# A change to a kernel

A Trainium2 kernel in raw Bass. Each change is traced through the code before it is run; then its result is given, and at the end why.

## The inputs

From the reference program:

~~~python
kernel_name = 'mk_vit_tower_d1_tok_img1024_r4_2ecd1b'
~~~

The reference program's inputs, by name, type and shape:

~~~text
x: float32 [32, 96, 96, 3]
L0_tok_W_proj: float32 [256, 768]
L0_tok_b_proj: float32 [256]
L0_tok_pos_emb: float32 [36, 256]
L0_attn_Wq: float32 [256, 256]
L0_attn_Wk: float32 [256, 256]
L0_attn_Wv: float32 [256, 256]
L0_attn_Wo: float32 [256, 256]
L0_ffn_gate_w: float32 [8, 256]
L0_ffn_w1: float32 [8, 256, 704]
L0_ffn_w2: float32 [8, 704, 256]
L0_ffn_w3: float32 [8, 256, 704]
L0_ffn_sw1: float32 [256, 384]
L0_ffn_sw2: float32 [384, 256]
L0_ffn_sw3: float32 [256, 384]
~~~

## The kernel

This version passes the check below. Parts that the changes do not touch are left out, as marked.

~~~python
from contextlib import ExitStack
import concourse.bass as bass
from concourse import mybir
F32 = mybir.dt.float32
F16 = mybir.dt.float16
I32 = mybir.dt.int32
U32 = mybir.dt.uint32
ALU = mybir.AluOpType
ACT = mybir.ActivationFunctionType
AX = mybir.AxisListType
P = 128
IMAGES, SIDE, CH, PATCH = 32, 96, 3, 16
PER_SIDE = SIDE // PATCH
SEQ = PER_SIDE * PER_SIDE
TOK = IMAGES * SEQ
D = 256
DC = D // P
PD = PATCH * PATCH * CH
PDC = PD // P
RUN = PATCH * CH
TILES = TOK // P
HEADS, HD = 16, 16
VW = 32
GIMG = 3
GT = GIMG * SEQ
GROUPS = -(-IMAGES // GIMG)
GPAD = GROUPS * GT
E, HID, SHID = 8, 704, 384
HALF = HID // 2
HC = -(-HID // P)
HLAST = HID - (HC - 1) * P
SHC = SHID // P
BLOCKS = (2 * TOK + E * (P - 1)) // P
SLOTS = BLOCKS * P
W1, W3, W2, WEXP = 0, DC * HID, 2 * DC * HID, 2 * DC * HID + HC * D
ROW = D + E + 1
SW = 2 * DC * SHID + SHC * D
STAGE = 3 * D
LATE_CHUNKS = ((), (0,), (1, 2), (3, 4), (5, 6), (7, 8), (9, 10), (11,), ())
WS, XS, HS = 256.0, 256.0, 16.0
PS, AS = 64.0, 64.0
QSCALE = HD ** -0.5 * AS / (XS * WS)
LN_EPS = 1e-5
ATT_EPS = 1e-6
def vit_moe(nc, x, w_proj, b_proj, pos_emb, wq, wk, wv, wo, gate_w, w1, w2, w3, sw1, sw2, sw3, out):
    ctx = ExitStack()
    with ctx:
        def sb(name, shape, dt=F32):
            return ctx.enter_context(nc.sbuf_tensor(name, shape, dt))
        def sem(name):
            return ctx.enter_context(nc.semaphore(name))
        slots_x = nc.dram_tensor("slots_x", [SLOTS, ROW], F32, kind="Internal").ap()
        acc = nc.dram_tensor("acc", [TOK + P, D], F32, kind="Internal").ap()
# ... lines 54 to 73 left out
        hres = sb("hres", [P, TILES, D])
        xh2 = sb("xh2", [P, TILES, ROW])
        ob = sb("ob", [P, 3 * PD])
        pxT = ob[:, 0:2 * PD].bitcast(F16).rearrange("p (s h q) -> p s h q", s=2, h=2)
# ... lines 78 to 95 left out
        stage_late = fw[:, o - 2 * D - HC * P // 2:o - 2 * D - HC * P // 2 + STAGE]
        assert 3 * ROW >= STAGE and o - 2 * D - HC * P // 2 >= PDC * D + 4 * D
        assert o - 2 * D - HC * P // 2 + STAGE <= PDC * D + 7 * D
        ident = sb("ident", [P, P])
# ... lines 100 to 115 left out
        def over(n):
            v = ob[:, small[0]:small[0] + n]
            small[0] += n
            assert small[0] <= 3 * PD
            return v
        def te(n=TILES):
            return over(n * E).rearrange("p (t e) -> p t e", e=E)
# ... lines 123 to 136 left out
        onehot = over(BLOCKS * E).rearrange("p (b e) -> p b e", e=E)
        meta = sb("meta", [P, BLOCKS, E + 1])
        wts = sb("wts", [P, BLOCKS])
        slot = sb("slot", [P, 2, TILES], I32)
        blk = sb("blk", [P, BLOCKS], I32)
        bank = [ctx.enter_context(nc.psum_tensor(f"bank{i}", [P, 512], F32)) for i in range(8)]
        OP = (5, 6, 7)
        S = {}
        def s(name):
            if name not in S:
                S[name] = sem(name)
            return S[name]
        for n in ("wproj_in w_in gate_in bias_in pos_in px_in0 px_in1 px_in2 stage_in0 stage_in1 stage_in2 w_scaled w_hi w_lo zero_done "
                  "pool_step ident_s consts w_tr fw_hi fw_lo gateT_s px_tr px_hi px_lo h_mm h_res st ag sd rs xh x_tr x_hi x_lo "
                  "qk_mm qk_hi qk_lo v_mm v_ev s_mm sq a_rdy o_mm o_raw o_turn o_z o_r o_n oT_mm oT_hi oT_lo pad_z "
                  "op_mm op_res st2 ag2 sd2 rs2 xh2_s x2_tr x2_f x2_hi x2_lo lg_mm rt ex_s pre_mm sel_s slot_s blk_s "
                  "g_mm g_act g_mul g_tr g_hi g_lo y_mm y_add scat x_in0 x_in1 bx_tr bx_hi bx_lo bg0 bg1 ba0 ba1 bm meta_in "
                  "stage_z tok_i bh_tr bh_hi bh_lo by_mm by_ev acc_init acc_add out_s pb_add").split():
            s(n)
# ... lines 156 to 159 left out
        def load_patches(eng, G, W):
            for w in range(2):
                c = (2 * W + w) * RUN
                eng.dma_start(px[64 * w:64 * w + 64, W, :].rearrange("p (a r) -> p a r", a=PATCH),
                              xv[G, :, :, c:c + RUN]).then_inc(s(f"px_in{W}"), 16)
        def expert_chunk(e, c):
            if c < 4:
                w, k = (w1, w3)[c // 2], c % 2
                return c * HID, HID, [(P, 1, 0, HID, w[bass.ds(e, 1), k * P:(k + 1) * P, :].rearrange("e p n -> p e n"))]
            rows = w2[bass.ds(e, 1)]
            if c == 4:
                return W2, 3 * D, [(P, 3, 0, 3 * D, rows[:, 0:3 * P, :].rearrange("e (k p) n -> p (e k) n", p=P))]
            return W2 + 3 * D, 3 * D, [
                (P, 2, 0, 2 * D, rows[:, 3 * P:5 * P, :].rearrange("e (k p) n -> p (e k) n", p=P)),
                (HLAST, 1, 2 * D, 3 * D, rows[:, 5 * P:HID, :].rearrange("e p n -> p e n"))]
        def shared_chunk(c):
            if c < 2:
                return c * DC * SHID, DC * SHID, [(P, DC, 0, DC * SHID, (sw1, sw3)[c].rearrange("(k p) n -> p k n", p=P))]
            k0, k1 = ((0, 2), (2, 3))[c - 2]
            return (2 * DC * SHID + k0 * D, (k1 - k0) * D,
                    [(P, k1 - k0, 0, (k1 - k0) * D, sw2[k0 * P:k1 * P, :].rearrange("(k p) n -> p k n", p=P))])
        def arrived(e, c):
            late = (32, 16, 16)[c % 3] if isinstance(e, int) and e >= 6 else 0
            return e * 32 + c // 3 * 16 + 16 + late if c % 3 < 2 else e * 48 + c // 3 * 32 + 16 + late
        def staged(c, late):
            return (stage[:, 0], stage[:, 1], stage_late if late else stage_early)[c % 3]
        def is_late(e):
            return isinstance(e, int) and e >= 6
        def load_chunk(eng, c, late, pieces, split):
            if split is not None:
                eng.wait_ge(s("w_lo"), split)
            for parts, k, lo, hi, src in pieces:
                eng.dma_start(staged(c, late)[0:parts, lo:hi].rearrange("p (k n) -> p k n", k=k),
                              src).then_inc(s(f"stage_in{c % 3}"), 16)
        def load_expert_chunk(eng, e, c):
            split = e * 6 + c - 2 + (4 if is_late(e) else 0)
            if isinstance(e, int) and e == 0 and c < 3:
                split = None
            elif isinstance(e, int) and e == 6 and c < 3:
                split = (40, 38, 39)[c]
            load_chunk(eng, c, is_late(e), expert_chunk(e, c)[2], split)
        def split_hi(act, dst, size, c, late, count):
            act.wait_ge(s(f"stage_in{c % 3}"), count)
            nc.scalar.activation(dst, staged(c, late)[:, 0:size], ACT.Copy, scale=WS).then_inc(s("w_hi"), 1)
        def split_lo_pool(pool, dst, hi, size, c, n):
            pool.wait_ge(s("w_hi"), n + 1)
            nc.gpsimd.tensor_scalar(staged(c, True)[:, 0:size], staged(c, True)[:, 0:size], WS, None,
                                    ALU.mult).then_inc(s("w_scaled"), 1)
            pool.wait_ge(s("w_scaled"), n - 35)
            nc.gpsimd.tensor_tensor(dst, staged(c, True)[:, 0:size], hi, ALU.subtract).then_inc(s("w_lo"), 1)
        def split_lo(dve, dst, hi, size, c, late, n):
            dve.wait_ge(s("w_hi"), n + 1)
            nc.vector.scalar_tensor_tensor(dst, staged(c, late)[:, 0:size], WS, hi, ALU.mult, ALU.subtract).then_inc(s("w_lo"), 1)
        def expert_at(e, half, off, size):
            return experts[:, bass.ds(e * (2 * WEXP) + (half * WEXP + off), size)]
        def expert_hi(act, e, c):
            off, size, _ = expert_chunk(e, c)
            split_hi(act, expert_at(e, 0, off, size), size, c, is_late(e), arrived(e, c))
        def expert_lo(dve, e, c):
            off, size, _ = expert_chunk(e, c)
            split_lo(dve, expert_at(e, 1, off, size), expert_at(e, 0, off, size), size, c, is_late(e),
                     e * 6 + c + (4 if is_late(e) else 0))
        def shared_hi(act, c):
            off, size, _ = shared_chunk(c)
            split_hi(act, shared_w[:, 0, off:off + size], size, c, True,
                     (6 * 48 if c % 3 == 2 else 6 * 32) + 16 * (c // 3) + 16)
        def shared_lo(pool, c):
            off, size, _ = shared_chunk(c)
            split_lo_pool(pool, shared_w[:, 1, off:off + size], shared_w[:, 0, off:off + size], size, c, 36 + c)
        def x1_at(half, c, T):
            return x1T[:, half, c, 0:TOK].rearrange("p (j t w) -> p t w j", t=TILES, w=2)[:, T]
        def turned_o(c, nj):
            return bank[7][:, c * GT:(c + 1) * GT].rearrange("p (j q) -> p q j", j=6)[:, :, 0:nj]
        @block.sync
        def _(sp):
            for W in range(3):
                load_patches(sp, 0, W)
            for T in range(3, TILES):
                sp.wait_ge(s("px_tr"), T - 2)
                load_patches(sp, T // 3, T % 3)
            sp.wait_ge(s("stage_z"), 1)
            for c in range(6):
                load_expert_chunk(sp, 0, c)
            with sp.Fori(1, 5) as e:
                for c in range(6):
                    load_expert_chunk(sp, e, c)
            for c in range(6):
                load_expert_chunk(sp, 5, c)
            for c in range(4):
                if c == 2:
                    sp.wait_ge(s("v_mm"), GROUPS)
                load_chunk(sp, c, True, shared_chunk(c)[2], 34 + c)
            for e in range(6, 8):
                for c in range(6):
                    load_expert_chunk(sp, e, c)
            sp.wait_ge(s("scat"), 16 * 2 * TILES)
            sp.dma_start(meta[:, :, :], slots_x.rearrange("(b p) d -> p b d", p=P)[:, :, D:ROW]).then_inc(s("meta_in"), 16)
            def load(b, a):
                sp.dma_start(xblk[:, a, :], slots_x[bass.ds(b * P, P), 0:D]).then_inc(s(f"x_in{a}"), 16)
            load(0, 0)
            load(1, 1)
            with sp.Fori(0, (BLOCKS - 3) // 2) as i:
                for a in (0, 1):
                    sp.wait_ge(s("bx_tr"), 2 * i + a + 1)
                    load(2 * i + a + 2, a)
            sp.wait_ge(s("bx_tr"), BLOCKS - 2)
            load(BLOCKS - 1, 0)
            sp.wait_ge(s("acc_add"), 16 * BLOCKS)
            sp.dma_start(outv, acc[0:TOK, :]).then_inc(s("out_s"), 16)
            sp.wait_ge(s("out_s"), 16)
        @block.gpsimd
        def _(pool):
            n = [0]
            def step(ins):
                n[0] += 1
                ins.then_inc(s("pool_step"), 1)
                pool.wait_ge(s("pool_step"), n[0])
            step(nc.gpsimd.memset(ident[:, :], 0.0))
            nc.gpsimd.affine_select(out=ident[:, :], in_=ident[:, :], compare_op=ALU.not_equal, fill=1.0,
                                    base=0, pattern=[[-1, P]], channel_multiplier=1).then_inc(s("ident_s"), 1)
            for w in range(2):
                for b in range(2):
                    pool.dma_start(hres[64 * w + b:64 * w + 64:2, :, :],
                                   pos_emb[18 * b + w:18 * b + 18:2, :].unsqueeze(0).to_broadcast([32, TILES, D])
                                   ).then_inc(s("pos_in"), 16)
            nc.gpsimd.memset(tri[:, :], 1.0)
            nc.gpsimd.memset(ones[:, :], 1.0)
            nc.gpsimd.memset(one[:, :], 1.0)
            nc.gpsimd.memset(eps[:, :], LN_EPS)
            nc.gpsimd.memset(even[:, :], 0.0)
            nc.gpsimd.memset(odd[:, :], QSCALE)
            step(nc.gpsimd.memset(amask[:, :], 1.0))
            step(nc.gpsimd.affine_select(out=tri[:, :], in_=tri[:, :], compare_op=ALU.is_gt, fill=0.0,
                                         base=0, pattern=[[1, P]], channel_multiplier=-1))
            for r in range(4):
                step(nc.gpsimd.memset(even[32 * r:32 * r + HD, :], QSCALE))
                step(nc.gpsimd.memset(odd[32 * r:32 * r + HD, :], 0.0))
            step(nc.gpsimd.affine_select(out=amask[0:GT, :], in_=amask[0:GT, :], compare_op=ALU.is_ge, fill=0.0,
                                         base=0, pattern=[[1, GT]], channel_multiplier=-1))
            nc.gpsimd.affine_select(out=amask[0:GT, :].rearrange("p (i q) -> p i q", i=GIMG),
                                    in_=amask[0:GT, :].rearrange("p (i q) -> p i q", i=GIMG),
                                    compare_op=ALU.is_ge, fill=0.0, base=0,
                                    pattern=[[-SEQ, GIMG], [0, SEQ]], channel_multiplier=1).then_inc(s("consts"), 1)
            pool.wait_ge(s("consts"), 1)
            nc.gpsimd.memset(stage_early[HLAST:P, 2 * D:], 0.0).then_inc(s("stage_z"), 1)
            pool.wait_ge(s("stage_z"), 1)
            nc.gpsimd.memset(x1T[:, :, :, TOK:GPAD], 0.0).then_inc(s("pad_z"), 1)
            step(nc.gpsimd.memset(vaug[:, :, :, HD:VW], 0.0))
            nc.gpsimd.memset(vaug[:, :, :, HD:HD + 1], 1.0).then_inc(s("pad_z"), 1)
            for e in range(E):
                nc.gpsimd.memset(rank[:, e:e + 1], float(E - e))
            for t in range(TILES):
                nc.gpsimd.memset(thr[:, t:t + 1], float(P * t))
            for b in range(BLOCKS):
                nc.gpsimd.memset(bidx[:, b:b + 1], float(b))
            nc.gpsimd.iota(tokid[:, :], pattern=[[2, TILES]], base=0, channel_multiplier=18).then_inc(s("tok_i"), 1)
            pool.wait_ge(s("pos_in"), 16 * 4)
            pool.wait_ge(s("bias_in"), 16)
            for T in range(0, TILES, 3):
                nc.gpsimd.tensor_tensor(hres[:, T:T + 3, :], hres[:, T:T + 3, :],
                                        bias_b.unsqueeze(1).to_broadcast([P, 3, D]), ALU.add).then_inc(s("pb_add"), 1)
            pool.wait_ge(s("w_tr"), 6)
            step(nc.gpsimd.memset(xh2[:, 0:3, :], 0.0))
            step(nc.gpsimd.iota(xh2[:, 0:3, ROW - 1:ROW].bitcast(I32), pattern=[[0, 3], [0, 1]], base=TOK,
                                channel_multiplier=1))
            sv = slots_x.rearrange("(n p) d -> p n d", p=P)
            for i, a in enumerate(range(0, BLOCKS, 3)):
                k = min(3, BLOCKS - a)
                pool.wait_ge(s("s_mm"), 4 * (i + 1))
                pool.dma_start(sv[:, a:a + k, :], xh2[:, 0:k, :]).then_inc(s("zero_done"), 16)
            pool.dma_start(acc[TOK:TOK + P, :], xh2[:, 0, 0:D]).then_inc(s("zero_done"), 16)
            pool.wait_ge(s("w_lo"), 36)
            for c in range(4):
                shared_lo(pool, c)
            pool.wait_ge(s("slot_s"), 1)
            pool.wait_ge(s("zero_done"), 16 * (-(-BLOCKS // 3) + 1))
            for T in range(TILES):
                for k in range(2):
                    pool.indirect_dma_start(slots_x, bass.IndirectOffsetOnAxis(slot[:, k, T:T + 1], 0),
                                            xh2[:, T, :], None).then_inc(s("scat"), 16)
            pool.wait_ge(s("acc_init"), 32 * TILES)
            pool.wait_ge(s("meta_in"), 16)
            for b in range(BLOCKS):
                if b:
                    pool.wait_ge(s("acc_add"), 16 * b)
                pool.wait_ge(s("by_ev"), b + 1)
                pool.indirect_dma_start(acc, bass.IndirectOffsetOnAxis(meta[:, b, E:E + 1].bitcast(I32), 0),
                                        ysb[:, b % 2, :], None, compute_op=ALU.add).then_inc(s("acc_add"), 16)
        @block.scalar
        def _(act):
            act.dma_start(wproj_nat, w_proj.rearrange("(c p) d -> p c d", p=P)).then_inc(s("wproj_in"), 16)
            act.dma_start(bias_b, b_proj.unsqueeze(0).to_broadcast([P, D])).then_inc(s("bias_in"), 16)
            for m, w in enumerate((wq, wk, wv, wo)):
                act.dma_start(w_nat[:, m], w.rearrange("(c p) d -> p c d", p=P)).then_inc(s("w_in"), 16)
            act.dma_start(gnat, gate_w).then_inc(s("gate_in"), 16)
            act.wait_ge(s("w_tr"), 1)
# ... lines 356 to 358 left out
            def w_hi(m):
                act.wait_ge(s("w_tr"), m + 2)
                nc.scalar.activation(wT[:, 0, m], bank[7][:, :], ACT.Copy, scale=WS).then_inc(s("fw_hi"), 1)
            def px_hi(T):
                act.wait_ge(s("px_tr"), T + 1)
                b = 2 * (T % 2)
                nc.scalar.activation(pxT[:, T % 2, 0, 0:512], bank[b][:, :], ACT.Copy, scale=PS).then_inc(s("px_hi"), 1)
                nc.scalar.activation(pxT[:, T % 2, 0, 512:PD], bank[b + 1][:, 0:D], ACT.Copy, scale=PS).then_inc(s("px_hi"), 1)
            def x_hi(T):
                act.wait_ge(s("x_tr"), T + 1)
                for c in range(DC):
                    ins = nc.scalar.activation(x1_at(0, c, T), bank[6][:, c * P:(c + 1) * P].rearrange("p (w j) -> p w j", w=2),
                                               ACT.Copy, scale=XS)
                ins.then_inc(s("x_hi"), 1)
            def std_dev(T, sfx):
                act.wait_ge(s("ag" + sfx), T + 1)
                nc.scalar.activation(std[:, T:T + 1], mv[:, T, 1:2], ACT.Sqrt, bias=eps[:, :]).then_inc(s("sd" + sfx), 1)
# ... lines 376 to 391 left out
            def v_ev(g, a):
                act.wait_ge(s("v_mm"), g + 1)
                nc.scalar.activation(vaug[0:GT, a, :, 0:HD], bank[1][0:GT, 0:D].rearrange("p (h d) -> p h d", h=HEADS),
                                     ACT.Copy, scale=1 / (XS * WS)).then_inc(s("v_ev"), 1)
            def qk_hi(g, a):
                act.wait_ge(s("qk_mm"), g + 1)
                b = bank[0][:, 0:4 * GT].rearrange("p (m q) -> p m q", m=4)
                nc.scalar.activation(qk[:, a, 0, 0:2, :], b[:, 0:2, :], ACT.Copy, scale=even[:, :])
                nc.scalar.activation(qk[:, a, 0, 2:4, :], b[:, 0:2, :], ACT.Copy, scale=odd[:, :])
                nc.scalar.activation(qk[:, a, 0, 4:6, :], b[:, 2:4, :], ACT.Copy,
                                     scale=AS / (XS * WS)).then_inc(s("qk_hi"), 1)
            def squares(g, a):
                for r in range(4):
                    act.wait_ge(s("s_mm"), 4 * g + r + 1)
                    nc.scalar.activation(probs[0:GT, a, 4 * r:4 * r + 4, :],
                                         bank[2 + r][0:GT, 0:4 * GT].rearrange("p (h q) -> p h q", h=4),
                                         ACT.Square, bias=one[0:GT, :], scale=1 / (AS * AS)).then_inc(s("sq"), 1)
            def oT_hi(g, nj):
                act.wait_ge(s("oT_mm"), g + 1)
                for c in range(DC):
                    ins = nc.scalar.activation(oT[:, 0, c, :, bass.ds(6 * g, nj)], turned_o(c, nj), ACT.Copy, scale=AS)
                ins.then_inc(s("oT_hi"), 1)
            def o_evict(g):
                act.wait_ge(s("o_mm"), g + 1)
                if not (isinstance(g, int) and g == 0):
                    act.wait_ge(s("o_turn"), g)
                nc.scalar.copy(oraw, bank[6][:, 0:4 * GT].rearrange("p (i q) -> p i q", i=4)).then_inc(s("o_raw"), 1)
# ... lines 419 to 452 left out
            def x2_ev(T):
                act.wait_ge(s("x2_tr"), T + 1)
                if T >= 2:
                    act.wait_ge(s("lg_mm"), T - 1)
                b = bank[2 + T % 2][:, 0:D]
                nc.scalar.copy(x2f[:, T % 2].rearrange("p c q -> p (c q)"), b).then_inc(s("x2_f"), 1)
                nc.scalar.activation(x2T[:, T, 0].rearrange("p c q -> p (c q)"), b, ACT.Copy,
                                     scale=XS).then_inc(s("x2_hi"), 1)
# ... lines 461 to 470 left out
            def g_act(T):
                act.wait_ge(s("g_mm"), T + 1)
                if T:
                    act.wait_ge(s("g_mul"), T)
                nc.scalar.activation(gate[:, 0:SHID], bank[2 * (T % 2)][:, 0:SHID], ACT.Silu,
                                     scale=1 / (XS * WS)).then_inc(s("g_act"), 1)
            def g_hi(T):
                act.wait_ge(s("g_tr"), T + 1)
                nc.scalar.activation(shid[:, 0].rearrange("p c q -> p (c q)"), bank[6][:, 0:SHID],
                                     ACT.Copy, scale=HS).then_inc(s("g_hi"), 1)
            def acc_init(T):
                act.wait_ge(s("y_add"), T + 1)
                for w in range(2):
                    act.dma_start(accv[T, w], hres[64 * w:64 * w + 64, T, :]).then_inc(s("acc_init"), 16)
            def bx_hi(b):
                act.wait_ge(s("bx_tr"), b + 1)
                nc.scalar.activation(xT[:, 0].rearrange("p c q -> p (c q)"), bank[7][:, 0:D], ACT.Copy,
                                     scale=XS).then_inc(s("bx_hi"), 1)
# ... lines 489 to 500 left out
            def silu(b):
                for i in range(2):
                    act.wait_ge(s(f"bg{i}"), b + 1)
                    nc.scalar.activation(gate[:, i * HALF:(i + 1) * HALF], bank[2 * i][:, 0:HALF], ACT.Silu,
                                         scale=1 / (XS * WS)).then_inc(s(f"ba{i}"), 1)
            def h_hi(b):
                act.wait_ge(s("bh_tr"), b + 1)
                nc.scalar.activation(hidT[:, 0, 0:4, :].rearrange("p c q -> p (c q)"), bank[4][:, :], ACT.Copy,
                                     scale=HS).then_inc(s("bh_hi"), 1)
                nc.scalar.activation(hidT[:, 0, 4, :], bank[5][:, 0:P], ACT.Copy, scale=HS)
                nc.scalar.activation(hidT[0:HLAST, 0, 5, :], bank[5][0:HLAST, P:2 * P], ACT.Copy,
                                     scale=HS).then_inc(s("bh_hi"), 1)
# ... lines 513 to 519 left out
        def _(dve):
            v = nc.vector
            for i in range(3):
                dve.wait_ge(s("fw_hi"), i + 1)
                v.scalar_tensor_tensor(wprojT[:, 1, i * 512:(i + 1) * 512], bank[4 + i][:, :], WS,
                                       wprojT[:, 0, i * 512:(i + 1) * 512], ALU.mult, ALU.subtract).then_inc(s("fw_lo"), 1)
            def w_lo(m):
                dve.wait_ge(s("fw_hi"), m + 4)
                v.scalar_tensor_tensor(wT[:, 1, m], bank[7][:, :], WS, wT[:, 0, m], ALU.mult,
                                       ALU.subtract).then_inc(s("fw_lo"), 1)
            def px_lo(T, i):
                c0, c1 = ((0, 512), (512, PD))[i]
                b = bank[2 * (T % 2) + i]
                dve.wait_ge(s("px_hi"), 2 * T + i + 1)
                v.scalar_tensor_tensor(pxT[:, T % 2, 1, c0:c1], b[:, 0:c1 - c0], PS, pxT[:, T % 2, 0, c0:c1],
                                       ALU.mult, ALU.subtract).then_inc(s("px_lo"), 1)
            def ln_res(T, res, mm, psum, scale):
                dve.wait_ge(s(mm), T + 1)
                v.scalar_tensor_tensor(hres[:, T, :], psum, scale, hres[:, T, :], ALU.mult, ALU.add).then_inc(s(res), 1)
            def ln_stats(T, sfx, res):
                dve.wait_ge(s(res), T + 1)
                v.bn_stats(stats[:, T, :], hres[:, T, :]).then_inc(s("st" + sfx), 1)
            def ln_moments(T, sfx):
                dve.wait_ge(s("st" + sfx), T + 1)
                v.bn_aggr(mv[:, T, :], stats[:, T, :]).then_inc(s("ag" + sfx), 1)
            def ln_rstd(T, sfx):
                dve.wait_ge(s("sd" + sfx), T + 1)
                v.reciprocal(rstd[:, T:T + 1], std[:, T:T + 1]).then_inc(s("rs" + sfx), 1)
            def ln_apply(T, sfx, xh, dst):
                dve.wait_ge(s("rs" + sfx), T + 1)
                v.tensor_scalar(dst, hres[:, T, :], mv[:, T, 0:1], rstd[:, T:T + 1], ALU.subtract,
                                ALU.mult).then_inc(s(xh), 1)
            def x_lo(T, c):
                dve.wait_ge(s("x_hi"), T + 1)
                v.scalar_tensor_tensor(x1_at(1, c, T), bank[6][:, c * P:(c + 1) * P].rearrange("p (w j) -> p w j", w=2),
                                       XS, x1_at(0, c, T), ALU.mult, ALU.subtract).then_inc(s("x_lo"), 1)
# ... lines 556 to 558 left out
            def patch_res(T):
                if T % 3 == 0:
                    dve.wait_ge(s("pb_add"), T // 3 + 1)
                ln_res(T, "h_res", "h_mm", bank[4 + T % 2][:, 0:D], 1 / (PS * WS))
# ... lines 563 to 565 left out
            for T in range(TILES):
# ... lines 567 to 573 left out
                if T < 4:
                    w_lo(T)
                if T + 1 < TILES:
                    patch_res(T + 1)
# ... lines 578 to 584 left out
            def qk_lo(g, a):
                dve.wait_ge(s("qk_hi"), g + 1)
                b = bank[0][:, 0:4 * GT].rearrange("p (m q) -> p m q", m=4)
                for m, scale in enumerate((even[:, :], odd[:, :], AS / (XS * WS))):
                    ins = v.scalar_tensor_tensor(qk[:, a, 1, 2 * m:2 * m + 2, :], b[:, 2 * (m // 2):2 * (m // 2) + 2, :],
                                                 scale, qk[:, a, 0, 2 * m:2 * m + 2, :], ALU.mult, ALU.subtract)
                ins.then_inc(s("qk_lo"), 1)
            def oT_lo(g, nj):
                dve.wait_ge(s("oT_hi"), g + 1)
                for c in range(DC):
                    at = [oT[:, h, c, :, bass.ds(6 * g, nj)] for h in range(2)]
                    ins = v.scalar_tensor_tensor(at[1], turned_o(c, nj), AS, at[0], ALU.mult, ALU.subtract)
                ins.then_inc(s("oT_lo"), 1)
            def masked(g, a):
                for r in range(4):
                    dve.wait_ge(s("sq"), 4 * g + r + 1)
                    pr = probs[0:GT, a, 4 * r:4 * r + 4, :]
                    v.scalar_tensor_tensor(pr, pr, 1.0, amask[0:GT, :].unsqueeze(1).to_broadcast([GT, 4, GT]),
                                           ALU.add, ALU.mult).then_inc(s("a_rdy"), 1)
            def o_norm(g, a):
                dve.wait_ge(s("o_turn"), g + 1)
                ov = bank[7][0:GT, :].rearrange("p (h d) -> p h d", h=HEADS)
                v.tensor_scalar(zz[0:GT, a, :], ov[:, :, HD], 2 * ATT_EPS, None, ALU.add).then_inc(s("o_z"), 1)
                dve.wait_ge(s("o_z"), g + 1)
                v.reciprocal(rz[0:GT, a, :], zz[0:GT, a, :]).then_inc(s("o_r"), 1)
                dve.wait_ge(s("o_r"), g + 1)
                v.tensor_tensor(onorm[0:GT, a, :].rearrange("p (h d) -> p h d", h=HEADS), ov[:, :, 0:HD],
                                rz[0:GT, a, :].unsqueeze(2).to_broadcast([GT, HEADS, HD]), ALU.mult).then_inc(s("o_n"), 1)
# ... lines 613 to 645 left out
            dve.wait_ge(s("tok_i"), 2)
            def x2_lo(T):
                dve.wait_ge(s("x2_hi"), T + 1)
                v.scalar_tensor_tensor(x2T[:, T, 1].rearrange("p c q -> p (c q)"), bank[2 + T % 2][:, 0:D], XS,
                                       x2T[:, T, 0].rearrange("p c q -> p (c q)"), ALU.mult,
                                       ALU.subtract).then_inc(s("x2_lo"), 1)
            def attended_res(T):
                ln_res(T, "op_res", "op_mm", bank[OP[T % 3]][:, 0:D], 1 / (AS * WS))
# ... lines 654 to 656 left out
            for T in range(TILES):
# ... lines 658 to 663 left out
                if T:
                    x2_lo(T - 1)
                if T + 1 < TILES:
                    ln_moments(T + 1, "2")
                if T < 2:
                    expert_lo(dve, 5, 4 + T)
            x2_lo(TILES - 1)
            n = [0]
            def step(ins):
                n[0] += 1
                ins.then_inc(s("rt"), 1)
                dve.wait_ge(s("rt"), n[0])
            def bc(col):
                return col.unsqueeze(2).to_broadcast([P, TILES, E])
# ... lines 678 to 681 left out
                step(v.tensor_reduce(lmax, lg, AX.X, ALU.max))
                step(v.tensor_tensor(ldiff, lg, bc(lmax), ALU.subtract))
                dve.wait_ge(s("ex_s"), 1)
                step(v.tensor_reduce(esum, ex, AX.X, ALU.add))
                step(v.reciprocal(rsum, esum))
                step(v.tensor_tensor(score, ex, bc(rsum), ALU.mult))
                step(v.tensor_reduce(w_1, score, AX.X, ALU.max))
                step(v.tensor_tensor(eq1, score, bc(w_1), ALU.is_equal))
                step(v.tensor_tensor(cand1, eq1, rank[:, :].unsqueeze(1).to_broadcast([P, TILES, E]), ALU.mult))
                step(v.tensor_reduce(best1, cand1, AX.X, ALU.max))
                step(v.tensor_tensor(sel1, cand1, bc(best1), ALU.is_equal))
                step(v.scalar_tensor_tensor(score2, sel1, -2.0, score, ALU.mult, ALU.add))
                step(v.tensor_reduce(w_2, score2, AX.X, ALU.max))
                step(v.tensor_tensor(eq2, score2, bc(w_2), ALU.is_equal))
                step(v.tensor_tensor(cand2, eq2, rank[:, :].unsqueeze(1).to_broadcast([P, TILES, E]), ALU.mult))
                step(v.tensor_reduce(best2, cand2, AX.X, ALU.max))
                step(v.tensor_tensor(sel2, cand2, bc(best2), ALU.is_equal))
                v.tensor_tensor(sel, sel1, sel2, ALU.add).then_inc(s("sel_s"), 1)
            def slot_weights():
                v.tensor_copy(xh2[:, :, ROW - 1].bitcast(I32), tokid[:, :])
                v.tensor_tensor(xh2[:, :, D:D + E], score, sel1, ALU.mult).then_inc(s("rt"), 1)
                n[0] += 1
                dve.wait_ge(s("rt"), n[0])
                step(v.tensor_tensor(ps1, score, sel2, ALU.mult))
                step(v.tensor_tensor(xh2[:, :, D:D + E], xh2[:, :, D:D + E], ps1, ALU.add))
            def count_tokens():
                v.memset(tsum[0][:, 0:8, :], 0.0)
                v.memset(tsum[1][:, 0:8, :], 0.0)
                v.memset(csum[0][:, 0:8], 0.0)
                v.memset(csum[1][:, 0:8], 0.0)
                dve.wait_ge(s("pre_mm"), 1)
                step(v.tensor_copy(tsum[0][:, 8:, :], bank[5][:, P:P + TILES * E].rearrange("p (t e) -> p t e", e=E)))
                for i, d in enumerate((1, 2, 4, 8)):
                    was, now = tsum[i % 2], tsum[1 - i % 2]
                    step(v.tensor_tensor(now[:, 8:, :], was[:, 8:, :], was[:, 8 - d:8 - d + TILES, :], ALU.add))
                step(v.tensor_tensor(cmp_n, incl[:, 7 + TILES, :].unsqueeze(2).to_broadcast([P, E, TILES]),
                                     thr[:, :].unsqueeze(1).to_broadcast([P, E, TILES]), ALU.is_gt))
                step(v.tensor_reduce(csum[0][:, 8:], cmp_n, AX.X, ALU.add))
                for i, d in enumerate((1, 2, 4)):
                    was, now = csum[i % 2], csum[1 - i % 2]
                    step(v.tensor_tensor(now[:, 8:], was[:, 8:], was[:, 8 - d:8 - d + E], ALU.add))
            def place_tokens():
                step(v.tensor_tensor(pos, bank[5][:, 0:TILES * E].rearrange("p (t e) -> p t e", e=E),
                                     incl[:, 7:7 + TILES, :], ALU.add))
                step(v.scalar_tensor_tensor(pos, ends[:, 7:7 + E].unsqueeze(1).to_broadcast([P, TILES, E]),
                                            float(P), pos, ALU.mult, ALU.add))
                v.tensor_tensor(ps1, pos, sel1, ALU.mult)
                step(v.tensor_tensor(ps2, pos, sel2, ALU.mult))
                v.tensor_reduce(slot1f, ps1, AX.X, ALU.add)
                step(v.tensor_reduce(slot2f, ps2, AX.X, ALU.add))
                v.tensor_copy(slot[:, 0, :], slot1f)
                v.tensor_copy(slot[:, 1, :], slot2f).then_inc(s("slot_s"), 1)
            def blocks_experts():
                step(v.tensor_tensor(cmp_b, ends[:, 8:].unsqueeze(1).to_broadcast([P, BLOCKS, E]),
                                     bidx[:, :].unsqueeze(2).to_broadcast([P, BLOCKS, E]), ALU.is_le))
                step(v.tensor_reduce(blkf, cmp_b, AX.X, ALU.add))
                v.tensor_scalar(blk[:, :], blkf, float(E - 1), None, ALU.min).then_inc(s("blk_s"), 1)
                step(v.tensor_scalar(rblk, blkf, float(E - 1), -1.0, ALU.min, ALU.mult))
                step(v.tensor_scalar(rblk, rblk, float(E), None, ALU.add))
                step(v.tensor_tensor(onehot, rank[:, :].unsqueeze(1).to_broadcast([P, BLOCKS, E]),
                                     rblk.unsqueeze(2).to_broadcast([P, BLOCKS, E]), ALU.is_equal))
            def g_mul(T):
                dve.wait_ge(s("g_act"), T + 1)
                if T:
                    dve.wait_ge(s("g_tr"), T)
                v.scalar_tensor_tensor(hid[:, 0:SHID], bank[2 * (T % 2) + 1][:, 0:SHID], 1 / (XS * WS), gate[:, 0:SHID],
                                       ALU.mult, ALU.mult).then_inc(s("g_mul"), 1)
            def g_lo(T):
                dve.wait_ge(s("g_hi"), T + 1)
                v.scalar_tensor_tensor(shid[:, 1].rearrange("p c q -> p (c q)"), bank[6][:, 0:SHID], HS,
                                       shid[:, 0].rearrange("p c q -> p (c q)"), ALU.mult,
                                       ALU.subtract).then_inc(s("g_lo"), 1)
            def y_add(T):
                dve.wait_ge(s("y_mm"), T + 1)
                v.scalar_tensor_tensor(hres[:, T, :], bank[4][:, 0:D], 1 / (HS * WS), hres[:, T, :],
                                       ALU.mult, ALU.add).then_inc(s("y_add"), 1)
            def bx_lo(b):
                dve.wait_ge(s("bx_hi"), b + 1)
                v.scalar_tensor_tensor(xT[:, 1].rearrange("p c q -> p (c q)"), bank[7][:, 0:D], XS,
                                       xT[:, 0].rearrange("p c q -> p (c q)"), ALU.mult,
                                       ALU.subtract).then_inc(s("bx_lo"), 1)
            def shared_tile(T):
                if T:
                    y_add(T - 1)
                g_lo(T)
                if T + 1 < TILES:
                    g_mul(T + 1)
                if T == 1:
                    dve.wait_ge(s("w_lo"), 40)
                for c in LATE_CHUNKS[T]:
                    expert_lo(dve, 6 + c // 6, c % 6)
            choose_experts()
            g_mul(0)
            slot_weights()
            count_tokens()
            shared_tile(0)
            place_tokens()
            shared_tile(1)
            blocks_experts()
            for T in range(2, TILES):
                shared_tile(T)
            bx_lo(0)
            y_add(TILES - 1)
            def slot_scores():
                dve.wait_ge(s("meta_in"), 16)
                step(v.tensor_tensor(erow, meta[:, :, 0:E], onehot, ALU.mult))
                step(v.tensor_reduce(wts[:, :], erow, AX.X, ALU.add))
            def mul(b):
                for i in range(2):
                    dve.wait_ge(s(f"ba{i}"), b + 1)
                    ins = v.scalar_tensor_tensor(hid[:, i * HALF:(i + 1) * HALF], bank[2 * i + 1][:, 0:HALF],
                                                 1 / (XS * WS), gate[:, i * HALF:(i + 1) * HALF], ALU.mult, ALU.mult)
                ins.then_inc(s("bm"), 1)
            def y_ev(b, a, added):
                if added is not None:
                    dve.wait_ge(s("acc_add"), added)
                dve.wait_ge(s("by_mm"), b + 1)
                v.tensor_scalar(ysb[:, a, :], bank[6][:, 0:D], wts[:, bass.ds(b, 1)], 1 / (HS * WS),
                                ALU.mult, ALU.mult).then_inc(s("by_ev"), 1)
            def h_lo(b):
                dve.wait_ge(s("bh_hi"), 2 * b + 1)
                v.scalar_tensor_tensor(hidT[:, 1, 0:4, :].rearrange("p c q -> p (c q)"), bank[4][:, :], HS,
                                       hidT[:, 0, 0:4, :].rearrange("p c q -> p (c q)"), ALU.mult, ALU.subtract)
                dve.wait_ge(s("bh_hi"), 2 * b + 2)
                v.scalar_tensor_tensor(hidT[:, 1, 4, :], bank[5][:, 0:P], HS, hidT[:, 0, 4, :], ALU.mult, ALU.subtract)
                v.scalar_tensor_tensor(hidT[0:HLAST, 1, 5, :], bank[5][0:HLAST, P:2 * P], HS, hidT[0:HLAST, 0, 5, :],
                                       ALU.mult, ALU.subtract).then_inc(s("bh_lo"), 1)
            for b in range(3):
                mul(b)
                bx_lo(b + 1)
                if b == 0:
                    slot_scores()
                if b:
                    y_ev(b - 1, (b - 1) % 2, None)
                h_lo(b)
            with dve.Fori(0, (BLOCKS - 5) // 2) as i:
                for a in (0, 1):
                    b = 2 * i + a + 3
                    mul(b)
                    bx_lo(b + 1)
                    y_ev(b - 1, a, 16 * (2 * i + a) + 16)
                    h_lo(b)
            for b in range(BLOCKS - 2, BLOCKS):
                mul(b)
                if b + 1 < BLOCKS:
                    bx_lo(b + 1)
                y_ev(b - 1, (b - 1) % 2, 16 * (b - 2))
                h_lo(b)
            y_ev(BLOCKS - 1, 0, 16 * (BLOCKS - 2))
        @block.tensor
        def _(pe):
            t = nc.tensor
            def passes(psum, stat, hi, lo, first, last):
                t.matmul(psum, stat(0), lo, start=first, stop=False)
                t.matmul(psum, stat(0), hi, start=False, stop=False)
                return t.matmul(psum, stat(1), hi, start=False, stop=last)
            def tr(T):
                pe.wait_ge(s(f"px_in{T % 3}"), 32 * (T // 3) + 32)
                for k in range(PDC):
                    ins = t.transpose(bank[2 * (T % 2) + k // 4][:, (k % 4) * P:(k % 4 + 1) * P],
                                      px[:, T % 3, k * P:(k + 1) * P], ident[:, :])
                ins.then_inc(s("px_tr"), 1)
            def turn_wproj():
                pe.wait_ge(s("wproj_in"), 16)
                for c in range(DC):
                    for k in range(PDC):
                        ins = t.transpose(bank[4 + k // 2][:, (k % 2) * D + c * P:(k % 2) * D + (c + 1) * P],
                                          wproj_nat[:, c, k * P:(k + 1) * P], ident[:, :])
                ins.then_inc(s("w_tr"), 1)
            def turn_w(m):
                if m == 0:
                    pe.wait_ge(s("w_in"), 64)
                else:
                    pe.wait_ge(s("fw_lo"), 3 + m)
                for c in range(DC):
                    for k in range(DC):
                        ins = t.transpose(bank[7][:, k * D + c * P:k * D + (c + 1) * P],
                                          w_nat[:, m, c, k * P:(k + 1) * P], ident[:, :])
                ins.then_inc(s("w_tr"), 1)
            def turn_gate():
                pe.wait_ge(s("gate_in"), 16)
                pe.wait_ge(s("fw_lo"), 7)
                for k in range(DC):
                    ins = t.transpose(bank[7][:, k * E:(k + 1) * E], gnat[:, k * P:(k + 1) * P], ident[0:E, 0:E])
                ins.then_inc(s("w_tr"), 1)
            def mm(T):
                pe.wait_ge(s("px_lo"), 2 * T + 2)
                if T == 0:
                    pe.wait_ge(s("fw_lo"), 3)
                elif T >= 2:
                    pe.wait_ge(s("h_res"), T - 1)
                for k in range(PDC):
                    ins = passes(bank[4 + T % 2][:, 0:D], lambda h: pxT[:, T % 2, h, k * P:(k + 1) * P],
                                 wprojT[:, 0, k * D:(k + 1) * D], wprojT[:, 1, k * D:(k + 1) * D], k == 0, k == PDC - 1)
                ins.then_inc(s("h_mm"), 1)
            def xt(T):
                pe.wait_ge(s("xh"), T + 1)
                if T:
                    pe.wait_ge(s("x_lo"), DC * T)
                for k in range(DC):
                    ins = t.transpose(bank[6][:, k * P:(k + 1) * P], xh1[:, T % 3, k * P:(k + 1) * P], ident[:, :])
                ins.then_inc(s("x_tr"), 1)
# ... lines 884 to 916 left out
            def scores(g, a):
                pe.wait_ge(s("qk_lo"), g + 1)
                for pair in ((0, 1), (2, 3)):
                    for c in range(DC):
                        for key, query in ((0, 1), (0, 0), (1, 0)):
                            for r in pair:
                                rows = slice(32 * r, 32 * r + 32)
                                ins = t.matmul(bank[2 + r][0:GT, 2 * c * GT:2 * (c + 1) * GT],
                                               qk[rows, a, key, 4 + c, :], qk[rows, a, query, c:c + 3:2, :],
                                               start=(key, query) == (0, 1), stop=key == 1)
                                if c == DC - 1 and key == 1:
                                    ins.then_inc(s("s_mm"), 1)
            def values(g, a):
                if not (isinstance(g, int) and g == 0):
                    pe.wait_ge(s("o_raw"), g)
                pe.wait_ge(s("v_ev"), g + 1)
                for r in range(4):
                    pe.wait_ge(s("a_rdy"), 4 * g + r + 1)
                    for i in range(4):
                        h = 8 * (i // 2) + 2 * r + i % 2
                        n = 32 * (h % 4)
                        ins = t.matmul(bank[6][n:n + VW, h // 4 * GT:(h // 4 + 1) * GT], vaug[0:GT, a, h, :],
                                       probs[0:GT, a, 4 * r + i, :], start=True, stop=True)
                ins.then_inc(s("o_mm"), 1)
            def by_query(g, before):
                pe.wait_ge(s("o_raw"), g + 1)
                if before:
                    pe.wait_ge(s("oT_lo"), g)
                for i in range(4):
                    ins = t.transpose(bank[7][0:GT, i * P:(i + 1) * P], oraw[:, i, :], ident[:, :])
                ins.then_inc(s("o_turn"), 1)
            def turn_o(g, a):
                pe.wait_ge(s("o_n"), g + 1)
                for k in range(DC):
                    ins = t.transpose(bank[7][:, k * GT:(k + 1) * GT], onorm[0:GT, a, k * P:(k + 1) * P],
                                      ident[0:GT, 0:GT])
                ins.then_inc(s("oT_mm"), 1)
            def attend(g, a):
                start = g if isinstance(g, int) else 2
                scores(g, a)
                if start >= 1:
                    by_query(g - 1, start >= 2)
                if start < GROUPS - 1:
                    project(g + 1, 1 - a)
                values(g, a)
                if start >= 1:
                    turn_o(g - 1, 1 - a)
            project(0, 0, first=True)
            attend(0, 0)
            attend(1, 1)
            attend(2, 0)
            with pe.Fori(1, 4) as i:
                attend(2 * i + 1, 1)
                attend(2 * i + 2, 0)
            attend(9, 1)
            attend(10, 0)
            by_query(GROUPS - 1, True)
            turn_o(GROUPS - 1, 0)
            pe.wait_ge(s("oT_lo"), GROUPS)
            def oproj(T):
                if T >= 3:
                    pe.wait_ge(s("op_res"), T - 2)
                for k in range(DC):
                    ins = passes(bank[OP[T % 3]][:, 0:D], lambda h: oT[:, h, k, 2 * T:2 * T + 2, :].rearrange("p w j -> p (w j)"),
                                 wT[:, 0, 3, k * D:(k + 1) * D], wT[:, 1, 3, k * D:(k + 1) * D], k == 0, k == DC - 1)
                ins.then_inc(s("op_mm"), 1)
            def x2t(T):
                pe.wait_ge(s("xh2_s"), T + 1)
                for k in range(DC):
                    ins = t.transpose(bank[2 + T % 2][:, k * P:(k + 1) * P], xh2[:, T, k * P:(k + 1) * P], ident[:, :])
                ins.then_inc(s("x2_tr"), 1)
            def logits(T):
                pe.wait_ge(s("x2_f"), T + 1)
                for k in range(DC):
                    ins = t.matmul(bank[4][:, T * E:(T + 1) * E], x2f[:, T % 2, k, :], gateT[:, k, :],
                                   start=(k == 0), stop=(k == DC - 1))
                ins.then_inc(s("lg_mm"), 1)
            def s_up(T):
                if T >= 2:
                    pe.wait_ge(s("g_mul"), T - 1)
                for i in range(2):
                    for k in range(DC):
                        o = (i * DC + k) * SHID
                        ins = passes(bank[2 * (T % 2) + i][:, 0:SHID], lambda h: x2T[:, T, h, k, :],
                                     shared_w[:, 0, o:o + SHID], shared_w[:, 1, o:o + SHID], k == 0, k == DC - 1)
                ins.then_inc(s("g_mm"), 1)
            for T in range(3):
                oproj(T)
            for T in range(TILES):
                if T >= 2:
                    pe.wait_ge(s("x2_lo"), T - 1)
                x2t(T)
                if T + 3 < TILES:
                    oproj(T + 3)
                if T:
                    logits(T - 1)
                if T == 7:
                    pe.wait_ge(s("w_lo"), 38)
                    s_up(0)
            logits(TILES - 1)
            pe.wait_ge(s("w_lo"), 40)
            pe.wait_ge(s("x2_lo"), TILES)
            s_up(1)
            pe.wait_ge(s("consts"), 1)
            pe.wait_ge(s("sel_s"), 1)
            selr = sel.rearrange("p t e -> p (t e)")
            t.matmul(bank[5][:, 0:TILES * E], tri[:, :], selr, start=True, stop=True)
            t.matmul(bank[5][:, P:P + TILES * E], ones[:, :], selr, start=True, stop=True).then_inc(s("pre_mm"), 1)
            def s_turn(T):
                pe.wait_ge(s("g_mul"), T + 1)
                if T:
                    pe.wait_ge(s("g_lo"), T)
                for k in range(SHC):
                    ins = t.transpose(bank[6][:, k * P:(k + 1) * P], hid[:, k * P:(k + 1) * P], ident[:, :])
                ins.then_inc(s("g_tr"), 1)
            def s_down(T):
                pe.wait_ge(s("g_lo"), T + 1)
                if T:
                    pe.wait_ge(s("y_add"), T)
                for k in range(SHC):
                    o = 2 * DC * SHID + k * D
                    ins = passes(bank[4][:, 0:D], lambda h: shid[:, h, k, :], shared_w[:, 0, o:o + D],
                                 shared_w[:, 1, o:o + D], k == 0, k == SHC - 1)
                ins.then_inc(s("y_mm"), 1)
            def bx(b, a, count):
                pe.wait_ge(s(f"x_in{a}"), count)
                for k in range(DC):
                    ins = t.transpose(bank[7][:, k * P:(k + 1) * P], xblk[:, a, k * P:(k + 1) * P], ident[:, :])
                ins.then_inc(s("bx_tr"), 1)
            for T in range(TILES):
                if 1 <= T < TILES - 1:
                    s_up(T + 1)
                if T:
                    s_down(T - 1)
                s_turn(T)
            bx(0, 0, 16)
            s_down(TILES - 1)
            pe.wait_ge(s("y_add"), TILES)
            pe.wait_ge(s("blk_s"), 1)
            pe.wait_ge(s("w_lo"), 52)
            def expert_of(b):
                return pe.value_load(blk[0:1, bass.ds(b, 1)], min_val=0, max_val=E - 1)
            def up(b):
                e = expert_of(b)
                pe.wait_ge(s("bx_lo"), b + 1)
                for i in range(2):
                    for j, base in enumerate((W1, W3)):
                        for k in range(DC):
                            o = base + k * HID + i * HALF
                            ins = passes(bank[2 * i + j][:, 0:HALF], lambda h: xT[:, h, k, :],
                                         expert_at(e, 0, o, HALF), expert_at(e, 1, o, HALF), k == 0, k == DC - 1)
                    ins.then_inc(s(f"bg{i}"), 1)
            def bturn(b):
                pe.wait_ge(s("bm"), b + 1)
                for k in range(HC):
                    m = P if k < HC - 1 else HLAST
                    ins = t.transpose(bank[4 + k // 4][0:m, (k % 4) * P:(k % 4 + 1) * P], hid[:, k * P:k * P + m],
                                      ident[:, :])
                ins.then_inc(s("bh_tr"), 1)
            def down(b):
                e = expert_of(b)
                pe.wait_ge(s("bh_lo"), b + 1)
                for k in range(HC):
                    m = P if k < HC - 1 else HLAST
                    o = W2 + k * D
                    ins = passes(bank[6][:, 0:D], lambda h: hidT[0:m, h, k, :], expert_at(e, 0, o, D)[0:m],
                                 expert_at(e, 1, o, D)[0:m], k == 0, k == HC - 1)
                ins.then_inc(s("by_mm"), 1)
            up(0)
            bx(1, 1, 16)
            bturn(0)
            with pe.Fori(0, (BLOCKS - 3) // 2) as i:
                for a in (0, 1):
                    b = 2 * i + a + 1
                    up(b)
                    bx(b + 1, a, 16 * i + 32)
                    down(b - 1)
                    bturn(b)
            up(BLOCKS - 2)
            bx(BLOCKS - 1, 0, 16 * ((BLOCKS + 1) // 2))
            down(BLOCKS - 3)
            bturn(BLOCKS - 2)
            up(BLOCKS - 1)
            down(BLOCKS - 2)
            bturn(BLOCKS - 1)
            down(BLOCKS - 1)
_INS = ["x", "L0_tok_W_proj", "L0_tok_b_proj", "L0_tok_pos_emb", "L0_attn_Wq", "L0_attn_Wk", "L0_attn_Wv", "L0_attn_Wo",
        "L0_ffn_gate_w", "L0_ffn_w1", "L0_ffn_w2", "L0_ffn_w3", "L0_ffn_sw1", "L0_ffn_sw2", "L0_ffn_sw3"]
def kernel(**inputs):
    import numpy as np
    import concourse.bacc as bacc
    from concourse.bass_utils import run_bass_kernel_spmd
    nc = bacc.Bacc("TRN2", target_bir_lowering=False, num_devices=1)
    arrays, args = {}, []
    for name in _INS:
        a = np.ascontiguousarray(inputs[name])
        arrays[f"in_{name}"] = a
        args.append(nc.dram_tensor(f"in_{name}", a.shape, mybir.dt.from_np(a.dtype), kind="ExternalInput").ap())
    args.append(nc.dram_tensor("out_0", (IMAGES, SEQ, D), F32, kind="ExternalOutput").ap())
# ... lines 1116 to 1119 left out
~~~

## The check

Each version is built for the chip and then run in the instruction-level simulator with its race detector on. The run must end, and the outputs must be finite and agree with the reference within bounds. A version can fail by a data race, a semaphore race, a deadlock, NaN or inf, wrong values, a read of memory that it has not written, or a refusal by the build. The simulator fills memory that was never written with NaN and refuses most reads of bytes that still belong to an earlier tile. The race detector takes semaphore waits and drains, with what follows from them, as order. Queue order serves between TensorE's matmuls and transposes, except in the row-tile case below; on another engine it does not order a compute instruction's write after an earlier compute instruction's read, whatever the distance. It also counts as data races, when nothing orders them, two engines on one PSUM bank and 32-partition quadrant, reads included; two matmuls from different row tiles of one tiling mode into one bank and quadrant; and two Pool instructions in which different Q7 cores both read or both write the same 16 partitions, the cores being counted from each operand's start partition. A wait on an engine's compute instruction covers its earlier compute instructions. Most reads of SBUF or PSUM bytes last written under another tensor's name are refused, padding included.

## Change 1, to the kernel above

~~~diff
--- before.py
+++ after.py
@@ -253,10 +253,10 @@
                 for c in range(6):
                     load_expert_chunk(sp, e, c)
             sp.wait_ge(s("scat"), 16 * 2 * TILES)
-            sp.dma_start(meta[:, :, :], slots_x.rearrange("(b p) d -> p b d", p=P)[:, :, D:ROW]).then_inc(s("meta_in"), 16)
             def load(b, a):
                 sp.dma_start(xblk[:, a, :], slots_x[bass.ds(b * P, P), 0:D]).then_inc(s(f"x_in{a}"), 16)
             load(0, 0)
+            sp.dma_start(meta[:, :, :], slots_x.rearrange("(b p) d -> p b d", p=P)[:, :, D:ROW]).then_inc(s("meta_in"), 16)
             load(1, 1)
             with sp.Fori(0, (BLOCKS - 3) // 2) as i:
                 for a in (0, 1):
@@ -774,8 +774,8 @@
             g_mul(0)
             slot_weights()
             count_tokens()
+            place_tokens()
             shared_tile(0)
-            place_tokens()
             shared_tile(1)
             blocks_experts()
             for T in range(2, TILES):
@@ -1010,11 +1010,9 @@
                     oproj(T + 3)
                 if T:
                     logits(T - 1)
-                if T == 7:
-                    pe.wait_ge(s("w_lo"), 38)
-                    s_up(0)
             logits(TILES - 1)
             pe.wait_ge(s("w_lo"), 40)
+            s_up(0)
             pe.wait_ge(s("x2_lo"), TILES)
             s_up(1)
             pe.wait_ge(s("consts"), 1)
~~~

### Trace

1. Inventory, in diff order.
 - Hunk 1 (sync): the `meta` load of `slots_x[..., D:ROW]`, which increments `meta_in`, moves from before `load(0, 0)` to between `load(0, 0)` and `load(1, 1)`.
 - Hunk 2 (vector): `place_tokens()` moves from after `shared_tile(0)` to before it. It touches `pos`, `ps1`, `ps2`, `slot1f`, `slot2f`, `slot`, bank 5, `rt` and `slot_s`.
 - Hunk 3 (tensor): `s_up(0)` leaves the T == 7 trip together with its `w_lo` 38 wait, and now follows `logits(8)` and the `w_lo` 40 wait. It touches banks 0 and 1, `x2T`, `shared_w` and `g_mm`.

2. Hunk 1, sources and targets. All three loads still follow `sp.wait_ge(s("scat"), 16 * 2 * TILES)`, that is 288, so all 18 scatters have landed. `meta` is its own `sb("meta", ...)`, and `load` writes `xblk`. The two DMAs need no order between them, since both only read `slots_x`.

3. Hunk 1, counts. `meta_in` still gets one increment of 16, and both Pool and `slot_scores` wait for 16. `x_in0` gets 16 from block 0, and its next increment comes from `load(2, 0)`, behind `bx_tr >= 1`. `bx(0, 0, 16)` has itself waited for the first 16, so no two loads in flight share that semaphore. The Trainium skill's caution on shared DMA semaphores does not bite.

4. Hunk 2, inputs. `place_tokens` reads `bank[5][:, 0:72]`. `count_tokens` has already done `dve.wait_ge(s("pre_mm"), 1)`, and `pre_mm` sits on the second matmul; the Trainium skill states that matmuls complete in program order, so the first one's columns are there too. `ends`, `incl`, `sel1` and `sel2` come from earlier instructions, and `count_tokens` ends on a `step` that waits for itself.

5. Hunk 2, does PE meet DVE on bank 5 now? After `pre_mm`, PE runs `s_up` (banks 0 to 3), `s_turn` (bank 6), `s_down` (bank 4) and `bx` (bank 7). The next bank 5 writer is `bturn(0)`, behind `bm`, which DVE raises after all shared tiles. No conflict.

6. Hunk 2, can DVE block PE or itself? `place_tokens` waits only on `rt`, its own counter. `n[0]` advances in issue order, so the values stay consistent. Then `g_lo(0)` needs `g_hi(0)`, from `g_tr` 1, from `s_turn(0)`, which needs `g_mul >= 1`; `g_mul(0)` precedes it all. The loop is open.

7. Hunk 2, later overwrites. The last readers are the two `tensor_copy` calls from `slot1f` and `slot2f`. After them come `g_lo` into `shid` and `g_mul` into `hid`, the same kind of writes that followed at `shared_tile(1)` before. Where the scratch views lie is partly left out, but the set of successors is not new.

8. Hunk 2, earlier `slot_s`. Does Pool scatter something unfinished? `slot_weights` precedes `place_tokens` on DVE, its last `step` having been waited for, so the `xh2` columns are final. `zero_done` is still waited for before the first scatter. No later writer of `xh2` is printed.
 Does SP then overwrite `xblk` too early? Before its `scat` wait SP must issue chunk (7, 5), whose split is 7*6+5-2+4 = 49. `w_lo` reaches 49 only after late chunk 8, in `shared_tile(5)`. That gate is unchanged, so the loads start no earlier relative to the shared tiles.

9. Hunk 3, data. `s_up(0)` needs `x2T[:, 0]` and the first two shared chunks. The T = 8 trip waited `x2_lo >= 7`, and `w_lo` 40 exceeds the old 38. Each Pool split waits `w_hi` n + 1, so the high halves are covered as well.

10. Hunk 3, banks. `s_up(0)` writes banks 0 and 1, last used for qk and v in attention. The loop's traffic is in banks 2 to 7: `x2_lo` reads 2 and 3, and `s_up(1)` keeps its `x2_lo >= TILES` wait. `s_up(2)` still waits `g_mul >= 1`. `g_mm` goes 1, 2 in the same order.

11. Hunk 3, is there a cycle through `w_lo` 40? SP issues the shared chunks at `w_lo` 34, 35, 36 and 37; DVE supplies 36 at T = 1 and Pool then gives 37 to 40, none of it printed as depending on `g_mm`. ACT's main order is left out. A cycle would need `g_act(0)` ahead of `shared_hi(3)` or `x2_ev(8)` there; nothing printed shows it. On DVE `g_mul(0)` follows `choose_experts()`, and `expert_lo` of late chunks follows `g_mul(1)` but waits on 40 itself, so DVE offers no such cycle.

12. Weighing. No fault is found; three independent reorderings keep their waits. The riskiest new access is the earlier scatter through `slot`, closed by `slot_s` on the last copy plus the `zero_done` wait. The remaining doubt is the unseen ACT order against the delayed `g_mm`. The forecast is that the check is passed.

Verdict before the run: it passes the check (chance of passing: 88 in 100).

### Result

The version passed the check.

## Why change 1 passed

A near version failed with a data race:

~~~text
PsumBankConflict: PSUM bank conflict (core 0): PE WRITE(bank2) and the earlier Activation READ(bank2) both use PSUM bank 2, partitions 0-31, and nothing orders them: the earlier instruction is Activation instruction #248 and engine PE is only synchronized with Activation instructions through #247.
Prior Instruction I-997 : ACT Activation out=[dt.float16@xa_set+4096:[[4752, 128], [1, 256]]] in=[dt.float32@bank2_set:[[512, 128], [1, 256]], 0, 256, 0] func=ActivationFunctionType.Copy  update:S[x2_hi]++1
[cut]
~~~

From that version to this one:

~~~diff
--- before.py
+++ after.py
@@ -1014,4 +1014,5 @@
             pe.wait_ge(s("w_lo"), 40)
             s_up(0)
+            pe.wait_ge(s("x2_lo"), TILES)
             s_up(1)
             pe.wait_ge(s("consts"), 1)
~~~

The tightest place is the end of the x2 loop in hunk 3. `s_up(1)` writes banks 2 and 3, and bank 2 is where `x2t(8)` put tile 8, since `2 + T % 2` is 2 for T = 8. `x2_ev(8)` reads that bank twice on Activation, with the copy raising `x2_f` and then the activation raising `x2_hi`. `x2_lo(8)` then reads it once more on Vector.

`logits(8)` waits only for `x2_f`, so PE knows of the first read alone. `pe.wait_ge(s("x2_lo"), TILES)` covers the rest: `x2_lo` reaches 9 only after Vector has waited for `x2_hi` 9 and done its own read.

The near version lacks that line and nothing else. Its message names a PE write to bank 2 against the Activation read that updates `x2_hi`, #248, with PE synchronized only through #247. That fits `s_up(1)` against `x2_ev(8)`, #247 likely being the copy.

The moved `s_up(0)` may stand before the wait because it writes banks 0 and 1 and reads `x2T[:, 0]`, which the loop's `x2_lo >= 7` already covers. The deciding rule, that two engines on one bank and 32-partition quadrant must be ordered, reads included, is in the message and in the Trainium skill's PSUM page, which calls such a collision a hardware error.

The trace in hindsight. The forecast was right. Step 10 decided it: it put `s_up(0)` in banks 0 and 1 and noted that `s_up(1)` keeps `x2_lo >= TILES`. It did not spell out that this wait carries `x2_hi` for bank 2, and step 12 ranked the Pool scatter as the riskiest access instead. Recounted: 16 * 2 * 9 = 288; the split for chunk (7, 5) is 49, reached with late chunk 8 in `shared_tile(5)`; the shared chunks wait for 34 to 37. Step 7 leaned on scratch views that are left out, and step 11 on the Activation order that is left out. The pass settles both doubts for the simulator only.

To carry over. When matmuls are moved around a PSUM wait, list the banks each one writes and check that every engine's last read of those banks is covered, since a wait on the first of two reads by one engine does not cover the second.
